# A change to a kernel

A Trainium2 kernel in raw Bass. Each change is traced through the code before it is run; then its result is given, and at the end why.

## The inputs

The reference program's inputs, by name, type and shape:

~~~text
x: float32 [128, 128, 256]
adj: int32 [128, 128, 128]
L0_gnn_weight: float32 [3, 256, 256]
L0_gnn_w_ih: float32 [768, 256]
L0_gnn_w_hh: float32 [768, 256]
L0_gnn_b_ih: float32 [768]
L0_gnn_b_hh: float32 [768]
L1_gnn_W: float32 [256, 256]
L1_gnn_a: float32 [1, 512]
~~~

## The kernel

This version passes the check below. Parts that the changes do not touch are left out, as marked.

~~~python
from contextlib import ExitStack
import concourse.bass as bass
from concourse import mybir
F32 = mybir.dt.float32
F32R = mybir.dt.float32r
F16 = mybir.dt.float16
I32 = mybir.dt.int32
ALU = mybir.AluOpType
ACT = mybir.ActivationFunctionType
AX_X = mybir.AxisListType.X
AX_XY = mybir.AxisListType.XY
AX_XYZ = mybir.AxisListType.XYZ
P = 128
D = 256
KC = D // P
GROUP = 4
T = GROUP * P
LAYERS = 3
# ... lines 19 to 22 left out
HSCALE = 2048.0
NSCALE = 16.0
VSCALE = 16.0
PSCALE = 16384.0
WTOP = 16384.0
ONE_BIT = 8388609.0
TINY = 1e-20
# ... lines 30 to 107 stand in the diff
    return p * 4 + 2 * a + c + 1
def per_graph(p, a, b):
    return p * 8 + 4 * a + b + 1
def per_gate(p, a, layer, c):
    return p * 12 + 4 * layer + 2 * a + c + 1
def per_later_layer(p, a, layer, c):
    return p * 8 + 4 * (layer - 1) + 2 * a + c + 1
def per_load(p):
    return p * 16 + 16
def wait_reached(engine, semaphore, count):
    if not (isinstance(count, int) and count < 1):
        engine.wait_ge(semaphore, count)
def graph_blocks(nc, x, adj, weight, w_ih, w_hh, b_ih, b_hh, att_w, att_a, out):
    graphs = x.shape[0]
    pairs = graphs // (2 * GROUP)
    assert x.shape[1:] == (P, D) and weight.shape[0] == LAYERS and graphs == pairs * 2 * GROUP
    ctx = ExitStack()
    with ctx:
        def sb(name, shape, dtype):
            return ctx.enter_context(nc.sbuf_tensor(name, shape, dtype))
        def sem(name):
            return ctx.enter_context(nc.semaphore(name))
        ident = sb("ident", [P, P], F32)
        wi_hi = sb("wi_hi", [P, LAYERS, KC, 3 * D], F16)
        wi_lo = sb("wi_lo", [P, LAYERS, KC, 3 * D], F16)
        wh_hi = sb("wh_hi", [P, KC, 3 * D], F16)
        wh_lo = sb("wh_lo", [P, KC, 3 * D], F16)
# ... lines 135 to 146 left out
        quarter, per_d, eps, minus_half = (consts[:, i, :] for i in range(4))
        def both(name, shape, dtype):
            return [sb(f"{name}{a}", shape, dtype) for a in range(2)]
# ... lines 150 to 160 stand in the diff
        def bank(name):
            return ctx.enter_context(nc.psum_tensor(name, [P, 512], F32))
        nb_bank, t_bank = bank("nb_bank"), bank("t_bank")
# ... lines 164 to 167 left out
        x_in_loaded = [sem(f"x_in_loaded{a}") for a in range(2)]
        adj_in_loaded = [sem(f"adj_in_loaded{a}") for a in range(2)]
        relu_gnn_ready, first_h_hi_ready = sem("relu_gnn_ready"), sem("first_h_hi_ready")
        adj_s_ready, first_h_lo_ready = sem("adj_s_ready"), sem("first_h_lo_ready")
# ... lines 172 to 181 stand in the diff
        def dram_group(view, index):
            return view[bass.ds(index, 1)].rearrange("n t b d -> (n t) b d")
        def exists(p):
            return not isinstance(p, int) or 0 <= p < pairs
        def load_gnn(sp, p, a):
            index = sp.snap(p * 2 + a)
            wait_reached(sp, relu_gnn_ready, per_group(p - 1, a))
            sp.dma_start(x_in[a][:], dram_group(x_v, index)).then_inc(x_in_loaded[a], 16)
            wait_reached(sp, adj_s_ready, per_group(p - 1, a))
            sp.dma_start(adj_in[a][:], dram_group(adj_v, index)).then_inc(adj_in_loaded[a], 16)
        def statistics(kind, source):
            for b in range(GROUP):
                last = nc.vector.bn_stats(stats[kind][:, b, :], source[:, b, :])
            last.then_inc(stats_ready[kind], 1)
        def stats_gnn(dve, p, a):
            dve.wait_ge(x_in_loaded[a], per_load(p))
            wait_reached(dve, ln_step["gnn"], (per_group(p, a) - 1) * LN_STEPS)
            statistics("gnn", x_in[a])
            dve.wait_ge(adj_in_loaded[a], per_load(p))
            wait_reached(dve, nb_done, per_gate(p - 1, a, 2, 1))
            nc.vector.tensor_scalar(adj_s[a][:], adj_in[a][:], 0.0, NSCALE / HSCALE, ALU.not_equal,
                                    ALU.mult).then_inc(adj_s_ready, 1)
# ... lines 204 to 211 stand in the diff
            for b in range(GROUP):
# ... lines 213 to 227 stand in the diff
            base = (per_group(p, a) - 1) * LN_STEPS
            st = stats[kind]
            total, gap, m2, gap2, gap2_4, m2_d, var, rstd, scaled, shift, var_eps = ln[kind]
            step = ln_step[kind]
            pool.wait_ge(stats_ready[kind], per_group(p, a))
            wait_reached(pool, last_read, per_group(p, a) - 1)
            nc.gpsimd.tensor_tensor(total, st[:, :, 1], st[:, :, 4], ALU.add).then_inc(step, 1)
# ... lines 235 to 247 left out
            pool.wait_ge(step, base + 8)
            nc.gpsimd.tensor_tensor(rstd, var_eps, minus_half, ALU.pow).then_inc(step, 1)
            pool.wait_ge(step, base + 9)
            nc.gpsimd.tensor_tensor(shift, scaled, rstd, ALU.mult).then_inc(step, 1)
        def products(bank_ap, terms, start=True, stop=True):
            todo = [m for w_hi, w_lo, d_hi, d_lo in terms for m in ((w_hi, d_hi), (w_hi, d_lo), (w_lo, d_hi))]
            for i, (w, d) in enumerate(todo):
# ... lines 255 to 296 stand in the diff
                                    ALU.subtract).then_inc(nb_lo_ready, 1)
        with ExitStack() as setup:
            def tmp(name, shape, dtype=F32):
                return setup.enter_context(nc.sbuf_tensor(name, shape, dtype))
            raw_ih = tmp("raw_ih", [P, GATES, D])
            raw_hh = tmp("raw_hh", [P, GATES, D])
            raw_w = tmp("raw_w", [P, LAYERS, KC, D])
# ... lines 304 to 326 left out
            COLS = (slice(0, 2 * D), slice(2 * D, 3 * D))
# ... lines 328 to 337 left out
            def setup_order(fill, side):
                for n, (what, where, which) in enumerate(fills):
                    fill(n, what, where, which)
                    if n == transposed - 1 and "peaks" in side:
                        side["peaks"]()
                    for stage, *group in SETUP_SIDE.get(n, ()):
                        if stage in side:
                            side[stage](0, *group)
# ... lines 346 to 359 left out
            with nc.Block() as block:
                @block.sync
                def _(sp):
                    ih_v = w_ih.rearrange("(c p) e -> p c e", p=P)
                    for half in range(2):
                        sp.dma_start(raw_ih[:, 3 * half:3 * half + 3], ih_v[:, 3 * half:3 * half + 3]).then_inc(
                            loaded["ih_tail" if half else "ih"], 16)
                    sp.dma_start(raw_w[:], weight.rearrange("l (c p) e -> p l c e", p=P)).then_inc(loaded["w"], 16)
                    sp.dma_start(raw_hh[:], w_hh.rearrange("(c p) e -> p c e", p=P)).then_inc(loaded["hh"], 16)
# ... lines 369 to 374 stand in the diff
                        sp.dma_start(bih[:], b_ih.rearrange("(c p) -> p c", p=P)).then_inc(loaded["bih"], 16)
                        sp.dma_start(bhh[:], b_hh.rearrange("(c p) -> p c", p=P)).then_inc(loaded["bhh"], 16)
                @block.gpsimd
                def _(pool):
                    nc.gpsimd.memset(ident[:], 0.0).then_inc(ident_ready, 1)
                    nc.gpsimd.memset(quarter, 0.25)
                    nc.gpsimd.memset(per_d, 1.0 / D)
# ... lines 382 to 389 left out
                def _(pe):
                    def fill(n, what, where, which):
# ... lines 392 to 415 left out
                        elif what == "att":
                            for j in range(KC):
                                last = nc.tensor.transpose(bank[:, j * P:(j + 1) * P],
                                                           raw_att[:, j, where * P:(where + 1) * P], ident[:])
                        elif what == "col":
                            for i in range(2):
                                for j in range(KC):
                                    last = nc.tensor.matmul(bank[:, i * D:(i + 1) * D],
                                                            att_col[:, i, j:j + 1].broadcast_to([P, P]),
                                                            raw_att[:, j, :], start=(j == 0), stop=(j == KC - 1))
                        else:
                            layer, k = where
                            cols = COLS[which]
                            pe.wait_ge(bank_read, transposed)
                            last = products(bank[:, 0:cols.stop - cols.start],
                                            [(w_hi[:, layer, e, k * P:(k + 1) * P], w_lo[:, layer, e, k * P:(k + 1) * P],
# ... lines 432 to 439 stand in the diff
                        if which[0] == "peak":
                            return
                        if n == transposed + 1:
                            act.wait_ge(scale_step, SCALED)
                        hi, _, scale = split_target(*which)
                        act.wait_ge(bank_full, n + 1)
# ... lines 446 to 452 stand in the diff
                    def peak(i, raw, axis, *whats):
                        for what in whats:
                            dve.wait_ge(loaded[what], 16)
# ... lines 456 to 485 left out
                    def fill(n, *which):
# ... lines 487 to 490 left out
                        hi, lo, scale = split_target(*which)
# ... lines 492 to 495 left out
                        hi = hi.bitcast(F32) if hi.dtype == F32R else hi
                        nc.vector.scalar_tensor_tensor(lo, banks[n % len(banks)][:, 0:lo.shape[-1]], scale, hi,
                                                       ALU.mult, ALU.subtract).then_inc(bank_read, 1)
                    def reduce_peaks():
                        peak(0, raw_ih, AX_XY, "ih", "ih_tail")
                        peak(1, raw_w, AX_XYZ, "w")
                        peak(2, raw_hh, AX_XY, "hh")
                        peak(3, raw_att, AX_XY, "att").then_inc(peaks_ready, 1)
# ... lines 504 to 510 stand in the diff
                    nc.vector.tensor_tensor(b_rz[:], bih[:, 0:4], bhh[:, 0:4], ALU.add).then_inc(bias_step, 1)
                    dve.wait_ge(bias_step, 1)
# ... lines 513 to 518 stand in the diff
        s12 = both("s12", [P, GROUP, 2], F32)
        row_scale = both("row_scale", [P, GROUP], F32)
        relu_att = sb("relu_att", [P, GROUP, D], F32)
        dot_terms = sb("dot_terms", [P, GROUP, 2, D], F32)
        vt_hi = sb("vt_hi", [P, KC, T], F16)
        vt_lo = sb("vt_lo", [P, KC, T], F16)
        hn_b = [sb(f"hn_b{c}", [P, T], F32) for c in range(2)]
# ... lines 526 to 528 left out
        n_out = [sb(f"n_out{c}", [P, T], F32) for c in range(2)]
        diff = [sb(f"diff{c}", [P, T], F32) for c in range(2)]
# ... lines 531 to 541 left out
        def after_gates(p):
            return isinstance(p, int) and p == pairs - 1
        def scores_bank(p, a):
            return hn_bank if after_gates(p) and a == 1 else s_bank
        def gather_bank(p, half):
            return r_bank if after_gates(p) and half == 1 else s_bank
        def attend_bank(p, half):
            return (z_bank, nb_bank)[half] if after_gates(p) else w_bank
# ... lines 550 to 563 stand in the diff
        rn_ready, n_pre_ready, diff_ready, zdiff_ready, h_ready = (sem("rn_ready"), sem("n_pre_ready"),
                                                                   sem("diff_ready"), sem("zdiff_ready"),
                                                                   sem("h_ready"))
        ht_lo_ready = sem("ht_lo_ready")
        u_lo_ready, vt_lo_ready, pt_lo_ready = sem("u_lo_ready"), sem("vt_lo_ready"), sem("pt_lo_ready")
        dots_ready = sem("dots_ready")
# ... lines 570 to 572 left out
        inv_ready, row_scale_ready, out_ready = sem("inv_ready"), sem("row_scale_ready"), sem("out_ready")
# ... lines 574 to 581 left out
        def all_pairs(engine, gate, side):
            for stage, *which in HEAD:
                if stage in side:
                    side[stage](0, *which)
            slots(0, gate, side)
            with engine.Fori(1, pairs - 1) as p:
                slots(p, gate, side)
            slots(pairs - 1, gate, side)
            for stage, *which in TAIL:
                if stage in side:
                    side[stage](pairs - 1, *which)
        with nc.Block() as block:
            @block.sync
            def _(sp):
# ... lines 596 to 622 stand in the diff
            def _(pe):
                def gate(p, a, layer, name, c):
# ... lines 625 to 637 stand in the diff
                        products(hn_bank[:], from_h).then_inc(hn_done, 1)
                    elif name == "r":
                        wait_reached(pe, tanh_r_ready, n - 1)
                        products(r_bank[:], from_h, stop=False)
                        if c == 0:
                            pe.wait_ge(nb_lo_ready, per_gate(p, a, layer, 1))
                        products(r_bank[:], from_nb, start=False).then_inc(r_done, 1)
                    elif name == "in":
                        wait_reached(pe, n_pre_ready, n - 1)
                        products(in_bank[:], from_nb).then_inc(in_done, 1)
                    else:
                        wait_reached(pe, tanh_z_ready, n - 1)
# ... lines 650 to 670 stand in the diff
                        pe.wait_ge(hn_ready, per_gate(p, 1, LAYERS - 1, 1))
                    else:
                        wait_reached(pe, vt_lo_ready, per_chunk(p, a, 0) - 1)
                    for b in range(GROUP):
                        last = nc.tensor.transpose(scores_bank(p, a)[:, b * P:(b + 1) * P],
                                                   s12[a][:, b, 1:2].broadcast_to([P, P]), ident[:])
                    last.then_inc(s2_done, 1)
                def probs_transpose(p, a):
                    pe.wait_ge(prob_ready, per_group(p, a))
                    for b in range(GROUP):
                        last = nc.tensor.transpose(s_bank[:, b * P:(b + 1) * P], prob[:, b, :], ident[:])
                    last.then_inc(probs_t_done, 1)
                def gather(p, a, half):
# ... lines 684 to 692 left out
                    for k in range(KC):
                        for i in range(2):
                            b = 2 * half + i
                            target = gather_bank(p, half)[:, (2 * k + i) * P:(2 * k + i + 1) * P]
                            cols = slice(k * P, (k + 1) * P)
                            last = products(target, [(u_hi[a][:, b, cols], u_lo[a][:, b, cols],
                                                      pt_hi[:, b, :], pt_lo[:, b, :])])
                    last.then_inc(gather_done, 1)
                def attend(p, a, half):
                    n = per_chunk(p, a, half)
                    pe.wait_ge(vt_lo_ready, n)
                    if after_gates(p) and a == 0:
                        pe.wait_ge(tanh_z_ready, per_gate(p, 1, LAYERS - 1, 1))
                        pe.wait_ge(nb_lo_ready, per_gate(p, 1, LAYERS - 1, 1))
                    else:
                        wait_reached(pe, out_ready, n - 2 if after_gates(p) else n - 1)
                    for i in range(2):
                        nodes = slice((2 * half + i) * P, (2 * half + i + 1) * P)
                        last = products(attend_bank(p, half)[:, i * D:(i + 1) * D],
                                        [(vt_hi[:, k, nodes], vt_lo[:, k, nodes], wa_hi[:, k, :], wa_lo[:, k, :])
# ... lines 713 to 719 stand in the diff
            def _(act):
                def gate(p, a, layer, name, c):
                    n = per_gate(p, a, layer, c)
                    if name == "hn":
                        act.wait_ge(hn_done, n)
# ... lines 725 to 727 left out
                    elif name == "r":
                        act.wait_ge(r_done, n)
                        wait_reached(act, rn_ready, n - 2)
                        nc.scalar.activation(tanh_r[c][:], r_bank[:], ACT.Tanh, bias=b_rz[:, c:c + 1],
                                             scale=down_half).then_inc(tanh_r_ready, 1)
                    elif name == "z":
                        act.wait_ge(n_pre_ready, n)
                        wait_reached(act, h_ready, n - 2)
                        nc.scalar.activation(n_out[c][:], n_pre[c][:], ACT.Tanh,
                                             bias=bih[:, 4 + c:5 + c]).then_inc(n_ready, 1)
                        act.wait_ge(z_done, n)
                        wait_reached(act, zdiff_ready, n - 2)
                        nc.scalar.activation(tanh_z[c][:], z_bank[:], ACT.Tanh, bias=b_rz[:, 2 + c:3 + c],
# ... lines 741 to 747 stand in the diff
                    wait_reached(act, dots_ready, per_group(p, a) - 1)
                    act.wait_ge(ln_step["att"], per_group(p, a) * LN_STEPS)
                    norm("att", x_res[a], relu_att, relu_att_ready)
                def split_att(p, a):
# ... lines 752 to 761 stand in the diff
                    for b in range(GROUP):
                        last = nc.scalar.activation(prob[:, b, :], score[:, b, :], ACT.Exp,
                                                    bias=minus_max[:, b:b + 1], accum_out=row_sum[:, b:b + 1])
                    last.then_inc(prob_ready, 1)
                def probs_transpose(p, a):
                    act.wait_ge(probs_t_done, per_group(p, a))
                    wait_reached(act, gather_done, per_chunk(p, a, 0) - 1)
                    nc.scalar.activation(pt_hi[:].rearrange("p b t -> p (b t)"), s_bank[:], ACT.Copy,
                                         scale=PSCALE).then_inc(pt_hi_ready, 1)
                def gather(p, a, half):
                    act.wait_ge(gather_done, per_chunk(p, a, half))
                    wait_reached(act, attend_done, per_chunk(p, a, 0) - 1)
                    nc.scalar.activation(vt_hi[:, :, 2 * P * half:2 * P * (half + 1)],
                                         gather_bank(p, half)[:].rearrange("p (k t) -> p k t", k=KC), ACT.Copy,
# ... lines 776 to 782 stand in the diff
            @block.vector
            def _(dve):
                def gate(p, a, layer, name, c):
                    n = per_gate(p, a, layer, c)
                    if name == "r":
# ... lines 788 to 790 left out
                        nc.vector.scalar_tensor_tensor(n_pre[c][:], tanh_r[c][:], 1.0, hn_b[c][:], ALU.add,
                                                       ALU.mult).then_inc(rn_ready, 1)
                    elif name == "in":
                        dve.wait_ge(rn_ready, n)
                        dve.wait_ge(in_done, n)
                        nc.vector.scalar_tensor_tensor(n_pre[c][:], in_bank[:], down_gate, n_pre[c][:], ALU.mult,
                                                       ALU.add).then_inc(n_pre_ready, 1)
                def update(p, a, layer, c):
# ... lines 799 to 805 stand in the diff
                                                   ALU.mult).then_inc(zdiff_ready, 1)
                    dve.wait_ge(zdiff_ready, n)
                    nc.vector.scalar_tensor_tensor(ht[a][:, c, :], diff[c][:], 0.5, n_out[c][:], ALU.mult,
                                                   ALU.add).then_inc(h_ready, 1)
# ... lines 810 to 825 stand in the diff
                    part = x_res[a][:, :, c * P:(c + 1) * P]
                    nc.vector.tensor_tensor(part, part, t_bank[:].rearrange("p (b t) -> p b t", b=GROUP),
                                            ALU.add).then_inc(x1_ready, 1)
                def split_att(p, a):
                    dve.wait_ge(u_hi_ready, per_group(p, a))
                    wait_reached(dve, gather_done, per_chunk(p, 0, 0) - 1)
                    nc.vector.scalar_tensor_tensor(u_lo[a][:], relu_att[:], HSCALE, u_hi[a][:], ALU.mult,
                                                   ALU.subtract).then_inc(u_lo_ready, 1)
                def dots(p, a, half):
                    for b in (2 * half, 2 * half + 1):
                        for i in range(2):
                            last = nc.vector.tensor_tensor_reduce(dot_terms[:, b, i, :], relu_att[:, b, :],
# ... lines 838 to 841 left out
                def scores(p, a):
# ... lines 843 to 874 left out
                def gather(p, a, half):
                    dve.wait_ge(vt_hi_ready, per_chunk(p, a, half))
                    part = slice(2 * P * half, 2 * P * (half + 1))
                    nc.vector.scalar_tensor_tensor(vt_lo[:, :, part],
                                                   gather_bank(p, half)[:].rearrange("p (k t) -> p k t", k=KC),
                                                   VSCALE / (HSCALE * PSCALE), vt_hi[:, :, part],
                                                   ALU.mult, ALU.subtract).then_inc(vt_lo_ready, 1)
# ... lines 882 to 904 stand in the diff
        "L1_gnn_a"]
def kernel(**inputs):
# ... lines 907 to 920 left out
~~~

## The check

Each version is built for the chip and then run in the instruction-level simulator with its race detector on. The run must end, and the outputs must be finite and agree with the reference within bounds. A version can fail by a data race, a semaphore race, a deadlock, NaN or inf, wrong values, a read of memory that it has not written, or a refusal by the build. The simulator fills memory that was never written with NaN and refuses most reads of bytes that still belong to an earlier tile.

## Change 1, to the kernel above

~~~diff
--- before.py
+++ after.py
@@ -30,78 +30,72 @@
 STEPS = ("hn0", "r0", "in0", "z0", "hn1", "r1", "in1", "z1")
 SIDE = {
     (0, 0): [("residual", 1, 0, -1), ("update", 1, 2, 1, -1)],
-    (0, 1): [("first_transpose", 1, 0, 0)],
+    (0, 1): [("load_gnn", 0, 1)],
     (0, 2): [("neighbours", 1, 0, 0, 0)],
     (0, 3): [("residual", 1, 1, -1), ("split_att", 0, -1)],
-    (0, 4): [("first_transpose", 1, 1, 0), ("update", 0, 0, 0, 0)],
+    (0, 4): [("update", 0, 0, 0, 0), ("split_state", 0, 1, 0, 0), ("transpose", 0, 1, 0, 0)],
     (0, 5): [("neighbours", 1, 0, 1, 0), ("dots", 0, 0, -1)],
     (0, 6): [("stats_att", 1, -1)],
     (0, 7): [("dots", 0, 1, -1)],
-    (1, 0): [("update", 0, 0, 1, 0)],
-    (1, 1): [("transpose", 0, 1, 0, 0)],
-    (1, 2): [("split_state", 0, 1, 0, 0), ("apply_att", 1, -1)],
-    (1, 3): [("transpose", 0, 1, 1, 0)],
-    (1, 4): [("update", 1, 0, 0, 0), ("neighbours", 0, 1, 0, 0)],
-    (1, 5): [("split_state", 0, 1, 1, 0)],
-    (1, 6): [("neighbours", 0, 1, 1, 0)],
+    (1, 0): [("update", 0, 0, 1, 0), ("split_state", 0, 1, 1, 0), ("transpose", 0, 1, 1, 0)],
+    (1, 2): [("neighbours", 0, 1, 0, 0), ("apply_att", 1, -1), ("load_gnn", 1, 1)],
+    (1, 4): [("update", 1, 0, 0, 0), ("split_state", 1, 1, 0, 0), ("transpose", 1, 1, 0, 0)],
+    (1, 5): [("neighbours", 0, 1, 1, 0)],
     (1, 7): [("split_att", 1, -1)],
-    (2, 0): [("update", 1, 0, 1, 0)],
-    (2, 1): [("transpose", 1, 1, 0, 0), ("scores", 0, -1)],
-    (2, 2): [("split_state", 1, 1, 0, 0)],
+    (2, 0): [("update", 1, 0, 1, 0), ("split_state", 1, 1, 1, 0), ("transpose", 1, 1, 1, 0)],
+    (2, 1): [("scores", 0, -1)],
+    (2, 2): [("neighbours", 1, 1, 0, 0)],
     (2, 3): [("softmax", 0, -1)],
-    (2, 4): [("update", 0, 1, 0, 0), ("split_state", 1, 1, 1, 0), ("neighbours", 1, 1, 0, 0)],
-    (2, 5): [("transpose", 1, 1, 1, 0)],
+    (2, 4): [("update", 0, 1, 0, 0), ("split_state", 0, 2, 0, 0), ("transpose", 0, 2, 0, 0)],
+    (2, 5): [("neighbours", 1, 1, 1, 0)],
     (2, 6): [("probs_transpose", 0, -1)],
-    (2, 7): [("neighbours", 1, 1, 1, 0)],
-    (3, 0): [("update", 0, 1, 1, 0)],
-    (3, 1): [("transpose", 0, 2, 0, 0), ("gather", 0, 0, -1)],
-    (3, 2): [("split_state", 0, 2, 0, 0), ("dots", 1, 0, -1)],
-    (3, 3): [("transpose", 0, 2, 1, 0), ("gather", 0, 1, -1)],
-    (3, 4): [("update", 1, 1, 0, 0), ("neighbours", 0, 2, 0, 0), ("dots", 1, 1, -1)],
-    (3, 5): [("split_state", 0, 2, 1, 0), ("attend", 0, 0, -1)],
-    (3, 6): [("neighbours", 0, 2, 1, 0)],
+    (3, 0): [("update", 0, 1, 1, 0), ("split_state", 0, 2, 1, 0), ("transpose", 0, 2, 1, 0)],
+    (3, 1): [("gather", 0, 0, -1)],
+    (3, 2): [("neighbours", 0, 2, 0, 0), ("dots", 1, 0, -1)],
+    (3, 3): [("gather", 0, 1, -1)],
+    (3, 4): [("update", 1, 1, 0, 0), ("split_state", 1, 2, 0, 0), ("transpose", 1, 2, 0, 0), ("dots", 1, 1, -1)],
+    (3, 5): [("attend", 0, 0, -1), ("neighbours", 0, 2, 1, 0)],
     (3, 7): [("attend", 0, 1, -1)],
-    (4, 0): [("update", 1, 1, 1, 0), ("scores", 1, -1)],
-    (4, 1): [("transpose", 1, 2, 0, 0)],
-    (4, 2): [("split_state", 1, 2, 0, 0), ("softmax", 1, -1)],
-    (4, 3): [("transpose", 1, 2, 1, 0), ("stats_gnn", 0, 1)],
-    (4, 4): [("update", 0, 2, 0, 0), ("neighbours", 1, 2, 0, 0)],
-    (4, 5): [("probs_transpose", 1, -1), ("split_state", 1, 2, 1, 0), ("apply_gnn", 0, 1)],
-    (4, 6): [("neighbours", 1, 2, 1, 0), ("split_gnn", 0, 1)],
+    (4, 0): [("update", 1, 1, 1, 0), ("split_state", 1, 2, 1, 0), ("transpose", 1, 2, 1, 0), ("scores", 1, -1),
+             ("load_att", 0, 0), ("store", 0, -1)],
+    (4, 2): [("neighbours", 1, 2, 0, 0), ("softmax", 1, -1)],
+    (4, 3): [("stats_gnn", 0, 1)],
+    (4, 4): [("update", 0, 2, 0, 0)],
+    (4, 5): [("probs_transpose", 1, -1), ("apply_gnn", 0, 1), ("neighbours", 1, 2, 1, 0)],
+    (4, 6): [("split_gnn", 0, 1), ("first_transpose", 0, 0, 1), ("first_transpose", 0, 1, 1)],
     (4, 7): [("gather", 1, 0, -1)],
     (5, 0): [("residual", 0, 0, 0), ("update", 0, 2, 1, 0)],
-    (5, 1): [("first_transpose", 0, 0, 1), ("gather", 1, 1, -1)],
+    (5, 1): [("gather", 1, 1, -1)],
     (5, 2): [("attend", 1, 0, -1), ("neighbours", 0, 0, 0, 1), ("stats_gnn", 1, 1)],
-    (5, 3): [("residual", 0, 1, 0), ("attend", 1, 1, -1)],
-    (5, 4): [("first_transpose", 0, 1, 1), ("update", 1, 2, 0, 0)],
+    (5, 3): [("residual", 0, 1, 0), ("attend", 1, 1, -1), ("load_att", 1, 0), ("store", 1, -1)],
+    (5, 4): [("update", 1, 2, 0, 0)],
     (5, 5): [("neighbours", 0, 0, 1, 1), ("stats_att", 0, 0)],
     (5, 6): [("apply_gnn", 1, 1)],
-    (5, 7): [("split_gnn", 1, 1), ("apply_att", 0, 0)],
+    (5, 7): [("split_gnn", 1, 1), ("first_transpose", 1, 0, 1), ("first_transpose", 1, 1, 1), ("apply_att", 0, 0)],
 }
 SETUP_SIDE = {
     9: [("stats_gnn", 0)],
     14: [("apply_gnn", 0)],
-    18: [("split_gnn", 0)],
+    18: [("split_gnn", 0), ("first_transpose", 0, 0), ("first_transpose", 0, 1)],
     20: [("stats_gnn", 1)],
-    23: [("first_transpose", 0, 0)],
     24: [("neighbours", 0, 0)],
-    26: [("first_transpose", 0, 1)],
     28: [("neighbours", 0, 1)],
 }
-HEAD = [("apply_gnn", 1), ("split_gnn", 1)]
+HEAD = [("load_att", 0), ("load_att", 1), ("apply_gnn", 1), ("split_gnn", 1), ("first_transpose", 1, 0),
+        ("first_transpose", 1, 1)]
 LAST_SLOT_SIDE = {
     (5, 0): [("residual", 0, 0, 0), ("update", 0, 2, 1, 0)],
     (5, 1): [("gather", 1, 1, -1), ("attend", 1, 0, -1)],
     (5, 2): [("residual", 0, 1, 0), ("stats_att", 0, 0)],
-    (5, 3): [("attend", 1, 1, -1)],
+    (5, 3): [("attend", 1, 1, -1), ("load_att", 1, 0), ("store", 1, -1)],
     (5, 4): [("update", 1, 2, 0, 0), ("apply_att", 0, 0)],
     (5, 5): [("split_att", 0, 0)],
 }
 TAIL = [("update", 1, 2, 1), ("residual", 1, 0), ("residual", 1, 1), ("stats_att", 1), ("dots", 0, 0),
         ("dots", 0, 1), ("scores", 0), ("apply_att", 1), ("split_att", 1), ("softmax", 0), ("dots", 1, 0),
         ("dots", 1, 1), ("probs_transpose", 0), ("scores", 1), ("gather", 0, 0), ("gather", 0, 1),
-        ("softmax", 1), ("attend", 0, 0), ("probs_transpose", 1), ("attend", 0, 1), ("gather", 1, 0),
-        ("gather", 1, 1), ("attend", 1, 0), ("attend", 1, 1)]
+        ("softmax", 1), ("attend", 0, 0), ("probs_transpose", 1), ("attend", 0, 1), ("store", 0), ("gather", 1, 0),
+        ("gather", 1, 1), ("attend", 1, 0), ("attend", 1, 1), ("store", 1)]
 def per_group(p, a):
     return p * 2 + a + 1
 def per_chunk(p, a, c):
@@ -150,11 +144,9 @@
         x_in = both("x_in", [P, GROUP, D], F32)
         adj_in = both("adj_in", [P, GROUP, P], I32)
         adj_s = both("adj_s", [P, GROUP, P], F16)
-        h_hi = both("h_hi", [P, KC, GROUP, P], F16)
-        h_lo = both("h_lo", [P, KC, GROUP, P], F16)
+        h_s = both("h_s", [P, KC, 2, GROUP, P], F16)
         ht = both("ht", [P, KC, T], F32)
-        ht_hi = [both(f"ht_hi{q}_", [P, KC, T], F16) for q in range(2)]
-        ht_lo = [both(f"ht_lo{q}_", [P, KC, T], F16) for q in range(2)]
+        ht_s = [both(f"ht_s{q}_", [P, KC, 2, T], F16) for q in range(2)]
         nb_hi = both("nb_hi", [P, KC, T], F16)
         nb_lo = both("nb_lo", [P, KC, T], F16)
         relu_gnn = sb("relu_gnn", [P, GROUP, D], F32)
@@ -172,10 +164,9 @@
         stats_ready = {k: sem(f"stats_{k}_ready") for k in KINDS}
         ln_step = {k: sem(f"ln_step_{k}") for k in KINDS}
         LN_STEPS = 10
-        first_ht_hi_ready, nb_hi_ready = sem("first_ht_hi_ready"), sem("nb_hi_ready")
-        first_ht_lo_ready, nb_lo_ready = sem("first_ht_lo_ready"), sem("nb_lo_ready")
-        h_lo_ready, x1_ready = sem("h_lo_ready"), sem("x1_ready")
-        nb_done, first_t_done = sem("nb_done"), sem("first_t_done")
+        nb_hi_ready, nb_lo_ready, nb_done, x1_ready = sem("nb_hi_ready"), sem("nb_lo_ready"), sem("nb_done"), sem("x1_ready")
+        first_ht_landed = [[sem(f"first_ht_landed{a}{c}") for c in range(KC)] for a in range(2)]
+        h_landed = [[[sem(f"h_landed{layer}{a}{c}") for c in range(KC)] for a in range(2)] for layer in range(1, LAYERS)]
         x_v = x.rearrange("(n b) t d -> n t b d", b=GROUP)
         out_v = out.rearrange("(n b) t d -> n t b d", b=GROUP)
         adj_v = adj.rearrange("(n b) s t -> n s b t", b=GROUP)
@@ -204,8 +195,8 @@
         def split_gnn(dve, p, a):
             dve.wait_ge(first_h_hi_ready, per_group(p, a))
             for c in range(KC):
-                last = nc.vector.scalar_tensor_tensor(h_lo[a][:, c], relu_gnn[:, :, c * P:(c + 1) * P], HSCALE,
-                                                      h_hi[a][:, c], ALU.mult, ALU.subtract)
+                last = nc.vector.scalar_tensor_tensor(h_s[a][:, c, 1], relu_gnn[:, :, c * P:(c + 1) * P], HSCALE,
+                                                      h_s[a][:, c, 0], ALU.mult, ALU.subtract)
             last.then_inc(first_h_lo_ready, 1)
         def norm(kind, source, target, ready):
             rstd, shift = ln[kind][7], ln[kind][9]
@@ -213,15 +204,17 @@
                 last = nc.scalar.activation(target[:, b, :], source[:, b, :], ACT.Relu,
                                             bias=shift[:, b:b + 1], scale=rstd[:, b:b + 1])
             last.then_inc(ready, 1)
+        z_done, ht_ready = sem("z_done"), sem("ht_ready")
+        def wait_last_gate(engine, p, a):
+            wait_reached(engine, z_done, per_gate(p, a, LAYERS - 1, KC - 1))
         def apply_gnn(act, p, a):
-            wait_reached(act, first_t_done, per_chunk(p, a, 0) - 1)
             wait_reached(act, first_h_lo_ready, per_group(p, a) - 1)
             act.wait_ge(ln_step["gnn"], per_group(p, a) * LN_STEPS)
             norm("gnn", x_in[a], relu_gnn, relu_gnn_ready)
             wait_reached(act, nb_done, per_gate(p - 1, a, 2, 1))
             act.wait_ge(relu_gnn_ready, per_group(p, a))
             for c in range(KC):
-                last = nc.scalar.activation(h_hi[a][:, c], relu_gnn[:, :, c * P:(c + 1) * P], ACT.Copy,
+                last = nc.scalar.activation(h_s[a][:, c, 0], relu_gnn[:, :, c * P:(c + 1) * P], ACT.Copy,
                                             scale=HSCALE)
             last.then_inc(first_h_hi_ready, 1)
         def norm_factors(pool, kind, p, a, last_read):
@@ -255,42 +248,29 @@
                 last = nc.tensor.matmul(bank_ap, w, d, start=start and i == 0,
                                         stop=stop and i == len(todo) - 1)
             return last
-        def group_transposes(source, blocks):
-            for b in range(GROUP):
-                last = nc.tensor.transpose(t_bank[:, b * P:(b + 1) * P], blocks(source, b), ident[:])
-            return last
-        def first_transpose_pe(pe, p, a, c):
-            pe.wait_ge(relu_gnn_ready, per_group(p, a))
-            wait_reached(pe, first_ht_lo_ready, per_chunk(p, a, c) - 1)
-            wait_reached(pe, x1_ready, per_chunk(p - 1, a, c))
-            group_transposes(relu_gnn, lambda s, b: s[:, b, c * P:(c + 1) * P]).then_inc(first_t_done, 1)
         def neighbours_pe(pe, p, a, layer, c):
             n = per_gate(p, a, layer, c)
             if layer == 0:
                 pe.wait_ge(first_h_lo_ready, per_group(p, a))
                 pe.wait_ge(adj_s_ready, per_group(p, a))
             else:
-                pe.wait_ge(h_lo_ready, per_later_layer(p, a, layer, c))
+                pe.wait_ge(h_landed[layer - 1][a][c], per_load(p))
             wait_reached(pe, nb_lo_ready, n - 1)
             for b in range(GROUP):
                 block_ap = nb_bank[:, b * P:(b + 1) * P]
-                nc.tensor.matmul(block_ap, h_hi[a][:, c, b, :], adj_s[a][:, b, :], start=True, stop=False)
-                last = nc.tensor.matmul(block_ap, h_lo[a][:, c, b, :], adj_s[a][:, b, :],
+                nc.tensor.matmul(block_ap, h_s[a][:, c, 0, b, :], adj_s[a][:, b, :], start=True, stop=False)
+                last = nc.tensor.matmul(block_ap, h_s[a][:, c, 1, b, :], adj_s[a][:, b, :],
                                         start=False, stop=True)
             last.then_inc(nb_done, 1)
-        def first_transpose_act(act, p, a, c):
-            act.wait_ge(first_t_done, per_chunk(p, a, c))
-            nc.scalar.activation(ht[a][:, c, :], t_bank[:], ACT.Copy)
-            nc.scalar.activation(ht_hi[0][a][:, c, :], t_bank[:], ACT.Copy,
-                                 scale=HSCALE).then_inc(first_ht_hi_ready, 1)
+        def first_transpose_sp(sp, p, a, c):
+            sp.wait_ge(first_h_lo_ready, per_group(p, a))
+            wait_reached(sp, nb_done, per_gate(p - 1, a, 2, 1))
+            wait_last_gate(sp, p - 1, a)
+            sp.dma_start_transpose(ht_s[0][a][:, c].rearrange("p s (b t) -> p (s b) t", b=GROUP),
+                                   h_s[a][:, c].rearrange("p s b t -> p (s b t)")).then_inc(first_ht_landed[a][c], 16)
         def neighbours_act(act, p, a, layer, c):
             act.wait_ge(nb_done, per_gate(p, a, layer, c))
             nc.scalar.activation(nb_hi[a][:, c, :], nb_bank[:], ACT.Copy).then_inc(nb_hi_ready, 1)
-        def low_part(lo, whole, hi, ready):
-            nc.vector.scalar_tensor_tensor(lo, whole, HSCALE, hi, ALU.mult, ALU.subtract).then_inc(ready, 1)
-        def first_transpose_dve(dve, p, a, c):
-            dve.wait_ge(first_ht_hi_ready, per_chunk(p, a, c))
-            low_part(ht_lo[0][a][:, c, :], t_bank[:], ht_hi[0][a][:, c, :], first_ht_lo_ready)
         def neighbours_dve(dve, p, a, layer, c):
             dve.wait_ge(nb_hi_ready, per_gate(p, a, layer, c))
             nc.vector.tensor_tensor(nb_lo[a][:, c, :], nb_bank[:], nb_hi[a][:, c, :],
@@ -369,6 +349,8 @@
                     sp.dma_start(raw_att[:], att_w.rearrange("(c p) f -> p c f", p=P)).then_inc(loaded["att"], 16)
                     load_gnn(sp, 0, 0)
                     load_gnn(sp, 0, 1)
+                    setup_order(lambda *fill: None, {
+                        "first_transpose": lambda *which: first_transpose_sp(sp, *which)})
                     with nc.allow_non_contiguous_dma(reason="small vectors, once"):
                         sp.dma_start(att_col[:], att_a.rearrange("o (w k p) -> p (o w) k", w=2, p=P)).then_inc(
                             loaded["col"], 16)
@@ -432,8 +414,7 @@
                                               ih_hi[:, e, cols], ih_lo[:, e, cols]) for e in range(KC)])
                         last.then_inc(bank_full, 1)
                     pe.wait_ge(ident_ready, 3)
-                    setup_order(fill, {"first_transpose": lambda *which: first_transpose_pe(pe, *which),
-                                       "neighbours": lambda p, a, c: neighbours_pe(pe, p, a, 0, c)})
+                    setup_order(fill, {"neighbours": lambda p, a, c: neighbours_pe(pe, p, a, 0, c)})
                 @block.scalar
                 def _(act):
                     def fill(n, *which):
@@ -446,7 +427,6 @@
                         nc.scalar.activation(hi, banks[n % len(banks)][:, 0:hi.shape[-1]], ACT.Copy,
                                              scale=scale).then_inc(hi_ready, 1)
                     setup_order(fill, {"apply_gnn": lambda p, a: apply_gnn(act, p, a),
-                                       "first_transpose": lambda *which: first_transpose_act(act, *which),
                                        "neighbours": lambda p, a, c: neighbours_act(act, p, a, 0, c)})
                 @block.vector
                 def _(dve):
@@ -504,7 +484,6 @@
                     setup_order(fill, {"peaks": reduce_peaks,
                                        "stats_gnn": lambda p, a: stats_gnn(dve, p, a),
                                        "split_gnn": lambda p, a: split_gnn(dve, p, a),
-                                       "first_transpose": lambda *which: first_transpose_dve(dve, *which),
                                        "neighbours": lambda p, a, c: neighbours_dve(dve, p, a, 0, c)})
                     for what in ("bih", "bhh"):
                         dve.wait_ge(loaded[what], 16)
@@ -513,6 +492,7 @@
                     nc.vector.tensor_scalar(b_rz[:], b_rz[:], 0.5, None, ALU.mult)
                     nc.vector.tensor_scalar(b_hn[:], bhh[:, 4:6], 0.5, None, ALU.mult)
         x_res = both("x_res", [P, GROUP, D], F32)
+        x_out = both("x_out", [P, GROUP, D], F32)
         adj_att = both("adj_att", [P, GROUP, P], I32)
         u_hi = both("u_hi", [P, GROUP, D], F16)
         u_lo = both("u_lo", [P, GROUP, D], F16)
@@ -550,14 +530,13 @@
         x_res_loaded = [sem(f"x_res_loaded{a}") for a in range(2)]
         adj_att_loaded = [sem(f"adj_att_loaded{a}") for a in range(2)]
         out_stored = [sem(f"out_stored{a}") for a in range(2)]
-        hn_done, r_done, in_done, z_done = sem("hn_done"), sem("r_done"), sem("in_done"), sem("z_done")
-        t_done, res_t_done = sem("t_done"), sem("res_t_done")
+        hn_done, r_done, in_done = sem("hn_done"), sem("r_done"), sem("in_done")
+        res_t_done = sem("res_t_done")
         gather_done, s2_done, probs_t_done, attend_done = (sem("gather_done"), sem("s2_done"), sem("probs_t_done"),
                                                        sem("attend_done"))
         hn_ready, tanh_r_ready, n_ready, tanh_z_ready = (sem("hn_ready"), sem("tanh_r_ready"), sem("n_ready"),
                                                          sem("tanh_z_ready"))
         ht_hi_ready = sem("ht_hi_ready")
-        h_hi_ready = sem("h_hi_ready")
         relu_att_ready = sem("relu_att_ready")
         u_hi_ready, vt_hi_ready, prob_ready, pt_hi_ready = (sem("u_hi_ready"), sem("vt_hi_ready"),
                                                              sem("prob_ready"), sem("pt_hi_ready"))
@@ -596,27 +575,22 @@
                 def store(p, a):
                     index = sp.snap(p * 2 + a)
                     sp.wait_ge(out_ready, per_chunk(p, a, 1))
-                    sp.dma_start(dram_group(out_v, index), x_res[a][:]).then_inc(out_stored[a], 16)
+                    sp.dma_start(dram_group(out_v, index), x_out[a][:]).then_inc(out_stored[a], 16)
                 def load_att(p, a):
                     index = sp.snap(p * 2 + a)
-                    wait_reached(sp, out_stored[a], per_load(p - 1))
+                    wait_reached(sp, out_ready, per_chunk(p - 1, a, 1))
                     sp.dma_start(x_res[a][:], dram_group(x_v, index)).then_inc(x_res_loaded[a], 16)
                     wait_reached(sp, mask_ready, per_group(p - 1, a))
                     sp.dma_start(adj_att[a][:], dram_group(adj_v, index)).then_inc(adj_att_loaded[a], 16)
-                def pair(p):
-                    for a in range(2):
-                        if exists(p + 1):
-                            load_gnn(sp, p + 1, a)
-                    for a in range(2):
-                        if exists(p - 1):
-                            store(p - 1, a)
-                        load_att(p, a)
-                pair(0)
-                with sp.Fori(1, pairs - 1) as p:
-                    pair(p)
-                pair(pairs - 1)
-                for a in range(2):
-                    store(pairs - 1, a)
+                def transpose(p, a, layer, c):
+                    sp.wait_ge(ht_lo_ready, per_later_layer(p, a, layer, c))
+                    sp.wait_ge(nb_done, per_gate(p, a, layer - 1, 1))
+                    sp.dma_start_transpose(h_s[a][:, c].rearrange("p s b t -> p (s b) t"),
+                                           ht_s[layer % 2][a][:, c].rearrange("p s t -> p (s t)")).then_inc(
+                                               h_landed[layer - 1][a][c], 16)
+                all_pairs(sp, lambda *step: None, {
+                    "load_gnn": lambda p, a: load_gnn(sp, p, a), "store": store, "load_att": load_att,
+                    "transpose": transpose, "first_transpose": lambda *which: first_transpose_sp(sp, *which)})
                 for a in range(2):
                     sp.wait_ge(out_stored[a], per_load(pairs - 1))
             @block.tensor
@@ -625,13 +599,14 @@
                     n = per_gate(p, a, layer, c)
                     row = {"hn": 4, "r": 0, "in": 4, "z": 2}[name] + c
                     cols = slice(row * P, (row + 1) * P)
-                    from_h = [(wh_hi[:, k, cols], wh_lo[:, k, cols], ht_hi[layer % 2][a][:, k, :],
-                               ht_lo[layer % 2][a][:, k, :]) for k in range(KC)]
+                    from_h = [(wh_hi[:, k, cols], wh_lo[:, k, cols], ht_s[layer % 2][a][:, k, 0, :],
+                               ht_s[layer % 2][a][:, k, 1, :]) for k in range(KC)]
                     from_nb = [(wi_hi[:, layer, k, cols], wi_lo[:, layer, k, cols], nb_hi[a][:, k, :],
                                 nb_lo[a][:, k, :]) for k in range(KC)]
                     if name == "hn":
                         if c == 0 and layer == 0:
-                            pe.wait_ge(first_ht_lo_ready, per_chunk(p, a, 1))
+                            for k in range(KC):
+                                pe.wait_ge(first_ht_landed[a][k], per_load(p))
                         elif c == 0:
                             pe.wait_ge(ht_lo_ready, per_later_layer(p, a, layer, 1))
                         wait_reached(pe, hn_ready, n - 1)
@@ -650,21 +625,12 @@
                         products(z_bank[:], from_h + from_nb).then_inc(z_done, 1)
                 def columns_of(source, b):
                     return source[:, b * P:(b + 1) * P]
-                def transpose(p, a, layer, c):
-                    pe.wait_ge(h_ready, per_gate(p, a, layer - 1, c))
-                    wait_reached(pe, h_lo_ready, per_later_layer(p, a, layer, c) - 1)
-                    if layer == 1 and a == 0 and c == 0:
-                        pe.wait_ge(first_ht_lo_ready, per_chunk(p, 1, 1))
-                    group_transposes(ht[a][:, c, :], columns_of).then_inc(t_done, 1)
                 def residual(p, a, c):
                     pe.wait_ge(h_ready, per_gate(p, a, LAYERS - 1, c))
                     wait_reached(pe, x1_ready, per_chunk(p, a, c) - 1)
-                    if a == 0 and c == 0:
-                        pe.wait_ge(h_lo_ready, per_later_layer(p, 1, 2, 1))
-                    if exists(p + 1) and (a, c) != (0, 0):
-                        before = (0, 0) if a == 0 else ((0, 1) if c == 0 else (1, 0))
-                        pe.wait_ge(first_ht_lo_ready, per_chunk(p + 1, *before))
-                    group_transposes(ht[a][:, c, :], columns_of).then_inc(res_t_done, 1)
+                    for b in range(GROUP):
+                        last = nc.tensor.transpose(t_bank[:, b * P:(b + 1) * P], ht[a][:, c, b * P:(b + 1) * P], ident[:])
+                    last.then_inc(res_t_done, 1)
                 def scores(p, a):
                     pe.wait_ge(dots_ready, per_group(p, a))
                     if after_gates(p) and a == 1:
@@ -713,7 +679,6 @@
                                          for k in range(KC)])
                     last.then_inc(attend_done, 1)
                 all_pairs(pe, gate, {
-                    "first_transpose": lambda *which: first_transpose_pe(pe, *which), "transpose": transpose,
                     "residual": residual, "neighbours": lambda *which: neighbours_pe(pe, *which), "gather": gather,
                     "scores": scores, "probs_transpose": probs_transpose, "attend": attend})
             @block.scalar
@@ -741,7 +706,7 @@
                                              scale=down_half).then_inc(tanh_z_ready, 1)
                 def split_state(p, a, layer, c):
                     act.wait_ge(h_ready, per_gate(p, a, layer - 1, c))
-                    nc.scalar.activation(ht_hi[layer % 2][a][:, c, :], ht[a][:, c, :],
+                    nc.scalar.activation(ht_s[layer % 2][a][:, c, 0, :], ht[a][:, c, :],
                                          ACT.Copy, scale=HSCALE).then_inc(ht_hi_ready, 1)
                 def apply_att(p, a):
                     wait_reached(act, u_lo_ready, per_group(p, a) - 1)
@@ -752,10 +717,6 @@
                     wait_reached(act, gather_done, per_chunk(p, 0, 0) - 1)
                     act.wait_ge(relu_att_ready, per_group(p, a))
                     nc.scalar.activation(u_hi[a][:], relu_att[:], ACT.Copy, scale=HSCALE).then_inc(u_hi_ready, 1)
-                def transpose(p, a, layer, c):
-                    act.wait_ge(t_done, per_later_layer(p, a, layer, c))
-                    nc.scalar.activation(h_hi[a][:, c].rearrange("p b t -> p (b t)"), t_bank[:], ACT.Copy,
-                                         scale=HSCALE).then_inc(h_hi_ready, 1)
                 def softmax(p, a):
                     act.wait_ge(minus_max_ready, per_group(p, a))
                     wait_reached(act, probs_t_done, per_group(p, a) - 1)
@@ -776,7 +737,6 @@
                                          scale=VSCALE / (HSCALE * PSCALE)).then_inc(vt_hi_ready, 1)
                 all_pairs(act, gate, {
                     "apply_gnn": lambda p, a: apply_gnn(act, p, a), "apply_att": apply_att, "split_state": split_state,
-                    "first_transpose": lambda *which: first_transpose_act(act, *which), "transpose": transpose,
                     "neighbours": lambda *which: neighbours_act(act, *which), "split_att": split_att,
                     "gather": gather, "softmax": softmax,
                     "probs_transpose": probs_transpose})
@@ -799,7 +759,10 @@
                     n = per_gate(p, a, layer, c)
                     dve.wait_ge(n_ready, n)
                     wait_reached(dve, h_ready, n - 2)
-                    nc.vector.tensor_tensor(diff[c][:], ht[a][:, c, :], n_out[c][:], ALU.subtract).then_inc(diff_ready, 1)
+                    if layer == 0:
+                        dve.wait_ge(ht_ready, per_chunk(p, a, c))
+                    nc.vector.scalar_tensor_tensor(diff[c][:], ht[a][:, c, :], 1.0 / HSCALE if layer == 0 else 1.0,
+                                                   n_out[c][:], ALU.mult, ALU.subtract).then_inc(diff_ready, 1)
                     dve.wait_ge(diff_ready, n)
                     dve.wait_ge(tanh_z_ready, n)
                     nc.vector.scalar_tensor_tensor(diff[c][:], tanh_z[c][:], 1.0, diff[c][:], ALU.add,
@@ -810,16 +773,12 @@
                 def split_state(p, a, layer, c):
                     q = layer % 2
                     dve.wait_ge(ht_hi_ready, per_later_layer(p, a, layer, c))
-                    low_part(ht_lo[q][a][:, c, :], ht[a][:, c, :], ht_hi[q][a][:, c, :], ht_lo_ready)
+                    nc.vector.scalar_tensor_tensor(ht_s[q][a][:, c, 1, :], ht[a][:, c, :], HSCALE, ht_s[q][a][:, c, 0, :],
+                                                   ALU.mult, ALU.subtract).then_inc(ht_lo_ready, 1)
                 def stats_att(p, a):
                     dve.wait_ge(x1_ready, per_chunk(p, a, 1))
                     wait_reached(dve, ln_step["att"], (per_group(p, a) - 1) * LN_STEPS)
                     statistics("att", x_res[a])
-                def transpose(p, a, layer, c):
-                    dve.wait_ge(h_hi_ready, per_later_layer(p, a, layer, c))
-                    nc.vector.scalar_tensor_tensor(h_lo[a][:, c].rearrange("p b t -> p (b t)"), t_bank[:], HSCALE,
-                                                   h_hi[a][:, c].rearrange("p b t -> p (b t)"), ALU.mult,
-                                                   ALU.subtract).then_inc(h_lo_ready, 1)
                 def residual(p, a, c):
                     dve.wait_ge(x_res_loaded[a], per_load(p))
                     dve.wait_ge(res_t_done, per_chunk(p, a, c))
@@ -882,23 +841,31 @@
                 def attend(p, a, half):
                     dve.wait_ge(attend_done, per_chunk(p, a, half))
                     dve.wait_ge(row_scale_ready, per_group(p, a))
+                    wait_reached(dve, out_stored[a], per_load(p - 1))
                     for i in range(2):
                         b = 2 * half + i
                         last = nc.vector.scalar_tensor_tensor(
-                            x_res[a][:, b, :], attend_bank(p, half)[:, i * D:(i + 1) * D],
+                            x_out[a][:, b, :], attend_bank(p, half)[:, i * D:(i + 1) * D],
                             row_scale[a][:, b:b + 1], x_res[a][:, b, :], ALU.mult, ALU.add)
                     last.then_inc(out_ready, 1)
                 all_pairs(dve, gate, {
                     "stats_gnn": lambda p, a: stats_gnn(dve, p, a), "split_gnn": lambda p, a: split_gnn(dve, p, a),
                     "stats_att": stats_att,
                     "update": update, "split_state": split_state,
-                    "first_transpose": lambda *which: first_transpose_dve(dve, *which),
-                    "transpose": transpose, "residual": residual, "split_att": split_att, "dots": dots,
+                    "residual": residual, "split_att": split_att, "dots": dots,
                     "neighbours": lambda *which: neighbours_dve(dve, *which), "gather": gather, "scores": scores,
                     "probs_transpose": probs_transpose, "attend": attend})
             @block.gpsimd
             def _(pool):
+                def whole_state(p, a, c):
+                    pool.wait_ge(first_ht_landed[a][c], per_load(p))
+                    wait_reached(pool, res_t_done, per_chunk(p - 1, a, c))
+                    nc.gpsimd.tensor_tensor(ht[a][:, c, :], ht_s[0][a][:, c, 0, :], ht_s[0][a][:, c, 1, :],
+                                            ALU.add).then_inc(ht_ready, 1)
+                whole_state(0, 0, 0)
+                whole_state(0, 0, 1)
                 all_pairs(pool, lambda *step: None, {
+                    "first_transpose": whole_state,
                     "stats_gnn": lambda p, a: norm_factors(pool, "gnn", p, a, relu_gnn_ready),
                     "stats_att": lambda p, a: norm_factors(pool, "att", p, a, relu_att_ready)})
 _INS = ["x", "adj", "L0_gnn_weight", "L0_gnn_w_ih", "L0_gnn_w_hh", "L0_gnn_b_ih", "L0_gnn_b_hh", "L1_gnn_W",
~~~

### Trace

1. Hunks in order.
 - Schedule tables: transposes move onto SP; `load_gnn`, `load_att` and `store` become scheduled stages; HEAD gains two `load_att` entries.
 - `h_s` and `ht_s` merge the high and low halves.
 - New semaphores: `first_ht_landed[a][c]`, `h_landed[layer-1][a][c]`, `ht_ready`. Four earlier ones go here.
 - `split_gnn` and `apply_gnn` write `h_s`; `z_done` moves up; `first_t_done` wait goes.
 - PE/ACT/DVE first transposes become `first_transpose_sp`.
 - Setup: SP runs `setup_order` before the small loads.
 - `x_out` is added (2 x 4 KiB per partition); `t_done` and `h_hi_ready` go.
 - SP: `store` reads `x_out`, `load_att` waits `out_ready`, `transpose` is a DMA, `pair` becomes `all_pairs`.
 - PE: gates read `ht_s`; `residual` loses two waits. ACT/DVE drop their transpose stages.
 - DVE `update` reads a scaled state at layer 0. DVE `attend` writes `x_out`.
 - Pool: `whole_state` rebuilds `ht`.

2. Transpose layout. Is each block right? `h_s[a][:, c]` is [128, 2, 4, 128], flattened to [128, 1024]. The destination is [128, 8, 128], eight blocks. Block (s, b) holds node by feature and becomes feature by node at column b*128+node. That matches `ht_s[0][a][:, k, 0, :]` as read by the gates. The later direction is the inverse. F16 is 2 bytes, both sides are SBUF, 128 is a multiple of 16, and SP is HWDGE, which the Trainium skill's DMA page requires. All transposes come from SP, so only one stream transposes.

3. `h_s` reuse. Can transpose layer 1 overwrite `h_s[0]` while it is read? Its waits are `ht_lo_ready` and `nb_done >= per_gate(p, a, 0, 1)`; for p=0, a=0 that is 2, both neighbour reads. The first transpose also reads it, but `ht_lo_ready` for layer 1 follows `h_ready`, which follows z gates that PE issued after both `first_ht_landed` waits. For p+1, `apply_gnn` waits `nb_done >= per_gate(p, a, 2, 1)`, after PE waited on the layer 2 landings. Ordered.

4. `ht_s[0]` reuse. The p+1 first transpose waits `wait_last_gate(sp, p - 1, a)`, e.g. z_done >= 10 for p=1, a=0. Gates of layer 2 are the last readers. The layer 2 DMA that reads it is covered by `nb_done` of layer 2, because PE waited on its landing. Pool's read precedes `ht_ready`, which `update` at layer 0 waits for. No gap there.

5. `ht` reuse. `whole_state(p+1, a, c)` waits `res_t_done >= per_chunk(p, a, c)`, after the residual read. The scale is HSCALE times the state, and `update` multiplies by `1.0 / HSCALE` at layer 0 only. `update` waits `ht_ready >= per_chunk(p, a, c)`. Pool calls run (0,0,0), (0,0,1) explicitly, then HEAD's (0,1,0), (0,1,1): 1, 2, 3, 4, matching the counts. Pool touches SBUF only.

6. Pool order at (4,6): `whole_state(p+1, 0, 1)` waits the residual of (5,3). Does PE need Pool before that? Neighbours at (5,2) need group (p+1,0), whose norm steps came at (4,3). `apply_gnn(1,1)` is only at (5,6). No cycle appears.

7. `t_bank` now serves only `residual`, and PE waits `x1_ready >= per_chunk - 1`, its only reader. The removed waits guarded removed users.

8. Setup order. SP waits `first_h_lo_ready >= 1` before issuing `att_col`. If the "col" fill stood before entry 18, PE would wait on a load SP had not issued. The `fills` list is left out, so this stays undecided.

9. `x_out`. The DVE wait is `out_stored[a] >= per_load(p-1)`; the store waits `out_ready >= per_chunk(p, a, 1)`. At the loop's first trip (p=1), `store(0,-1)` handles p=0 at (4,0), and `attend(0,0,-1)` for p=1 comes in pair 2 with the wait at 16. It closes.

10. `load_att` calls, run by hand. The table form is (stage, arguments..., offset): TAIL's `("update", 1, 2, 1)` against SIDE's `("update", 1, 2, 1, -1)` fixes the last entry as an offset. HEAD calls `side[stage](0, *which)`, so SP executes `load_att(0, 0)` and `load_att(0, 1)`. Then `slots(0, ...)` meets (4,0) `("load_att", 0, 0)`: a=0, offset 0, so `load_att(0, 0)` again. (5,3) gives `load_att(0, 1)` again. Is the second call held? `wait_reached(sp, out_ready, per_chunk(-1, 0, 1))` has count -2 and is skipped; `mask_ready` has count `per_group(-1, 0)` = -1, skipped too. The body of `slots` is left out, but the other HEAD entries have no counterpart at offset 0 in slot tables, and `exists(0)` is true, so no printed line drops this one.

11. Consequence at p=0. The first DMA writes `x_res[0]` and adds 16 to `x_res_loaded[0]`. SP never waits for it. The second DMA writes the same 4 KiB per partition. The Trainium skill's DMA page says that two DMAs on one queue are not ordered, since descriptors are pipelined and only the full semaphore count shows landing. So these two writes race. Is the first landing perhaps waited for elsewhere before (4,0)? The only printed wait on `x_res_loaded[0]` is in DVE `residual`, first used for a=0 at (5,0), after (4,0), so it cannot order the second issue.

12. It continues on DVE. `residual(0,0,0)` waits `x_res_loaded[0] >= 16`, met by the HEAD load alone. It then reads and writes `part` of `x_res[0]` while the second DMA may still write it. The same happens on `x_res[1]` from (5,3) against `residual(1,0,-1)`. At p=1 the wait is `per_load(1)` = 32, already met by HEAD plus the p=0 slot load, so the p=1 load is not covered. At the last pair, `per_load(pairs-1)` is met one load early. `adj_att_loaded` shifts the same way.

13. The counts also let different increments meet a wait, a semaphore fault on the same semaphore. It appears when DVE waits, at (5,0). The overlapping destination writes exist from the second issue at (4,0).

14. Weighing. Transposes, state rebuild and `x_out` close on printed waits. The doubled `load_att` for pair 0 leaves two writes of `x_res[0]` unordered on every schedule, and later leaves DVE unordered with the loads. The setup "col" order is only possible, and hidden. The forecast is a data race on `x_res`/`adj_att`, with a semaphore race as the next most likely report.

Verdict before the run: it fails with a data race (chance of passing: 9 in 100).

### Result

The version failed with a data race.

~~~text
RaceCondition: Single-core race (core 0)
READ(x_res0) without proper synchronization with prior op WRITE(x_res0) that updates x_res_loaded0 to 32, but this READ only waited on x_res_loaded0 >= 16. The prior op is SDMA packets on HWDGE queue of SP (qSPDynamicHW) engines 0,1,2,3,4,5,6,7,8,9,10,11,12,13,14,15 (#32 on engine 0).
Prior Instruction I-566 :  SP DMACopy out=[dt.float32@x_res0_set:[[1024, 128], [256, 4], [1, 256]]] in=[dt.float32@in_x_dram_set:[[256, 128], [32768, 4], [1, 256]]] queue=qSPDynamicHW mode=Copy oob_is_err=True cce_op=AluOpType.bypass single_packet=False ant_dge_precooked=True  update:S[x_res_loaded0]+=16
Current Instruction I-4211 : DVE TensorTensor wait:S[res_t_done]>=1 out=[dt.float32@x_res0_set:[[1024, 128], [256, 4], [1, 128]]] in=[dt.float32@x_res0_set:[[1024, 128], [256, 4], [1, 128]], dt.float32@t_bank_set:[[512, 128], [1, 512]]] op=AluOpType.add  update:S[x1_ready]++1
~~~

## Trying a fix

Steps 10 to 12 found it. The count 32 belongs to the second pair-0 load, `("load_att", 0, 0)` at (4, 0); the READ in `residual` waited only for 16, which the `HEAD` load supplies. Both `load_att` entries in `HEAD` must go, covering `x_res1` and `adj_att` too.

~~~diff
--- before.py
+++ after.py
@@ -82,5 +82,5 @@
     28: [("neighbours", 0, 1)],
 }
-HEAD = [("load_att", 0), ("load_att", 1), ("apply_gnn", 1), ("split_gnn", 1), ("first_transpose", 1, 0),
+HEAD = [("apply_gnn", 1), ("split_gnn", 1), ("first_transpose", 1, 0),
         ("first_transpose", 1, 1)]
 LAST_SLOT_SIDE = {
~~~

Each pair then has one load per group, at (4, 0) and (5, 3), so `per_load(p)` counts exactly the loads up to pair p. Both stand before their residuals, and the `out_ready` waits name attends placed no later. No memory or semaphore is added. The remaining risk is a second fault later in the run, in the transposes, `whole_state` or the left-out `slots`, that the early stop hid. Chance of passing: 82 in 100.

The patched version passed the check.

The run confirms that one load per group and pair is enough: with both `HEAD` entries gone the check passes, though the patched version was not run on a chip. This is a cure, since the second write of pair 0 is gone and each load has its own count. It gives up the chance to start the pair 0 loads before the slots. Skipping the slot loads for pair 0 would be another place, but it needs more code.

## Why change 1 failed

The deciding rule is one completion count per load: a wait for `per_load(p)` covers the load that its reader needs only if that load is among the first p + 1 to add to its semaphore. Before the change `pair(p)` called `load_att(p, a)` once per pair, which kept that true. The Trainium skill's DMA page says that only the full count shows landing and that DMAs on one queue are not ordered. A chip could thus read stale rows, or have raw `x` overwrite the residual sum (not run).

The trace in hindsight. The forecast was right. Step 10 decided it by running the `HEAD` and slot calls by hand, and step 12 reached the exact read. Recounted, the -2 and -1 of step 10, the 16 and 32 of step 12 and the 10 of step 4 hold.

Steps 11 and 14 put the two unordered writes first; the message names the later DVE read instead. The run does not report the write pair, and steps 11 and 14 call it a race too readily. No wait on `x_res_loaded` lies between the two loads, but `HEAD` issues the group 1 first transposes after its loads. SP reaches (4, 0) only after the `ht_lo_ready` wait of `transpose(0, 1, 1, 0)`, which follows the landing of those transposes. A completion increment lands only after every earlier write of its engine. If those transposes use all 16 engines, as their 128 partitions suggest, the `HEAD` writes have landed before the second load is issued. The same chain then weakens step 13 for pair 0: the second load's increments come after the ones that the wait for 16 counted, so they are no semaphore race. Nothing in it orders the second load's write before the DVE read, which is the reported fault. Step 10 rested on the left-out body of `slots`, which the count of 32 bears out. Step 8's doubt about "col" is settled for the simulator: the failing run got past setup, and the patched version keeps that order and passes.

To carry over. When loads move from a per-pair loop into prologue and slot tables, count how often each load runs for the first pair and compare the semaphore total with the count that each reader waits for.
